# A change to a kernel

A Trainium2 kernel in Tile for eight cores. Each change is traced through the code before it is run; then its result is given, and at the end why.

## The inputs

From the reference program:

~~~python
kernel_name = 'mk_conv_seq_d1_conv_nhwc128_f3ea0d'
~~~

The reference program's inputs, by name, type and shape, before any split over the cores:

~~~text
x: bfloat16 [2, 256, 128, 128]
L0_conv_ln_t_w: bfloat16 [128]
L0_conv_ln_t_b: bfloat16 [128]
L0_conv_t_wi: bfloat16 [384, 128]
L0_conv_t_bi: bfloat16 [384]
L0_conv_t_wo: bfloat16 [128, 128]
L0_conv_t_bo: bfloat16 [128]
L0_conv_ln_f_w: bfloat16 [128]
L0_conv_ln_f_b: bfloat16 [128]
L0_conv_f_wi: bfloat16 [384, 128]
L0_conv_f_bi: bfloat16 [384]
L0_conv_f_wo: bfloat16 [128, 128]
L0_conv_f_bo: bfloat16 [128]
L0_conv_ln_n_w: bfloat16 [128]
L0_conv_ln_n_b: bfloat16 [128]
L0_conv_w1: bfloat16 [512, 128]
L0_conv_b1: bfloat16 [512]
L0_conv_w2: bfloat16 [128, 512]
L0_conv_b2: bfloat16 [128]
~~~

## The kernel

This version passes the check below. Lines that stand in the diff are not repeated here, as marked.

~~~python
import numpy as np
import ml_dtypes
from concourse import mybir, bass
from concourse.libnrt import PhysicalAddress, get_fabric, logical_to_physical_core_id
BF = mybir.dt.bfloat16
F32 = mybir.dt.float32
ACT = mybir.ActivationFunctionType
ALU = mybir.AluOpType
EPS = 1e-5
SCALE = 1.0 / float(np.sqrt(32.0))
NEG = -30000.0
P = "L0_conv_"
def input_shard_spec():
    return {}
def peer(arm, rank):
    base = arm.logical - arm.logical % 8
    return PhysicalAddress.from_phys(logical_to_physical_core_id(base + rank, arm.node_id_4))
def mask_of(a, b):
    return get_fabric().get_dma_mask(a.rid, int(a.se_id), b.rid, int(b.se_id))
def kernel(tc, ins, outs):
    nc = tc.nc
    out = outs[0]
    x = ins["x"]
    PE, VE, SC, GP, SP = nc.tensor, nc.vector, nc.scalar, nc.gpsimd, nc.sync
    k = np.arange(128)
# ... lines 26 to 32 stand in the diff
    es = contextlib.ExitStack()
    with es:
        pool = lambda name, bufs: es.enter_context(tc.sbuf_pool(name=name, bufs=bufs))
# ... lines 36 to 42 stand in the diff
        psM = es.enter_context(tc.psum_pool(name="psM", bufs=3))
        psH = es.enter_context(tc.psum_pool(name="psH", bufs=1))
        hbank = psH.tile([128, 2, 4, 128], BF, name="hbank")
        h_free = [0, 1]
        xs = big.tile([128, 2, 2, 2048], BF, name="xs")
        xF = big.tile([128, 2, 8, 512], BF, name="xF")
# ... lines 49 to 85 stand in the diff
                in_=x[b, bass.ds(pid * 32, 32), :, :].rearrange("t f c -> (t f c)").rearrange("(m p e) -> p m e", p=128, e=512))
        def exp_ln_table():
            SC.add_instruction(mybir.InstLoadActFuncSet(
                name=nc.get_next_instruction_name(), act_func_set_id=6, ins=[], outs=[]))
        eps_t = cp.tile([128, 1], F32, name="eps_t")
        VE.memset(eps_t[:], EPS)
        ones_row = cp.tile([128, 128], BF, name="ones_row")
        VE.memset(ones_row[:], 0.0)
        VE.memset(ones_row[0:1, :], 1.0)
        def wT(src, n, name, scale=None, keep=False):
            ps = psM.tile([128, n, 128], BF, tag="m", name="ps_" + name)
            for i in range(n):
                PE.transpose(ps[:, i], src[:, i], ident)
            raw = None
            if scale is None or keep:
                raw = cp.tile([128, n, 128], BF, name=name + "_raw")
                VE.tensor_copy(raw[:], ps[:])
            if scale is None:
                return raw, raw
            o = cp.tile([128, n, 128], BF, name=name)
            VE.tensor_scalar_mul(o[:], ps[:], scale)
            return raw, o
        def vec(lhs_list, rhs, add, name, dt=F32):
            n = len(lhs_list)
            ps = psM.tile([128, 512], F32, tag="m", name="psv_" + name)
            for i, l in enumerate(lhs_list):
                PE.matmul(ps[:, i:i + 1], lhsT=l, rhs=rhs, start=True, stop=True)
# ... lines 113 to 172 stand in the diff
        def op(engs, fn, deps=(), acq=(), rel=(), key=0.0, mode=None, ready=0.0):
            o = Op()
            o.engs, o.fn, o.acq, o.rel, o.key, o.mode, o.ready = engs, fn, acq, rel, key, mode, ready
            o.deps = [(d if isinstance(d, tuple) else (d, None)) for d in deps if d is not None]
            o.n = len(ops)
            o.succ = []
            ops.append(o)
            return o
        P_, V_, A_, G_ = "P", "V", "A", "G"
        ENG = {V_: VE, A_: SC, G_: GP, P_: PE}
        def copy_on(e, out_, in_):
            if e == A_:
                SC.copy(out_, in_)
            else:
                ENG[e].tensor_copy(out_, in_)
# ... lines 188 to 197 stand in the diff
                d.hi = h_free.pop(0)
                d.tps = hbank[:, d.hi]
                for i in range(4):
                    PE.transpose(d.tps[:, i], src()[:, i].rearrange("p a b -> p (a b)") if len(src().shape) == 4
                                 else src()[:, i], ident)
            def f2(e):
                h_free.append(d.hi)
                if out_tag is None:
                    view(e, d.tps)
                    return
                t = tp[out_tag].tile([128, 4, 128], BF, name=out_tag, tag=out_tag)
                setattr(d, out_tag, t)
                if view is None:
                    copy_on(e, t[:], d.tps)
                else:
                    view(e, t, d.tps)
            a = op({P_: 280}, f1, deps, acq=["h"], rel=rel, key=key)
            return op(engs, f2, [a], acq=[out_tag] if out_tag else [], rel=["h"], key=key)
        va_free = list(range(NB["v"]))
        def qkv_ops(d, w, xT, key):
            def pq(e):
                d.qp = psM.tile([128, 4, 128], F32, tag="m", name="q_ps")
                PE.matmul(d.qp[:], lhsT=w["wq"], rhs=d.xT[:], start=True, stop=True)
            def eq(e):
                d.q = tp["q"].tile([128, 4, 128], BF, name="q", tag="q")
                if e == A_:
                    SC.activation(d.q[:], d.qp[:], ACT.Identity, bias=w["bq"][:, 0:1])
                else:
                    VE.tensor_scalar_add(d.q[:], d.qp[:], w["bq"][:, 0:1])
            def pk(e):
                d.kp = psM.tile([128, 4, 128], F32, tag="m", name="k_ps")
                PE.matmul(d.kp[:], lhsT=w["wk"], rhs=d.xT[:], start=True, stop=True)
            def ek(e):
                d.k = tp["k"].tile([128, 4, 128], BF, name="k", tag="k")
                copy_on(e, d.k[:], d.kp[:])
            def pv(e):
                d.vp = psM.tile([128, 4, 128], F32, tag="m", name="v_ps")
                for i in range(4):
                    PE.matmul(d.vp[:, i], lhsT=d.xT[:, i], rhs=w["wv"], start=True, stop=True)
            def ev(e):
                d.vi = va_free.pop(0)
                d.v = va[d.vi]
                copy_on(e, d.v[:, :, :, 0:32], d.vp[:].rearrange("p i (h d) -> p i h d", h=4))
            a = op({P_: 270}, pq, [xT], acq=["m"], key=key + 0.1)
            oq = op({A_: 575, V_: 665}, eq, [a], acq=["q"], rel=["m"], key=key + 0.1)
            a = op({P_: 270}, pk, [xT], acq=["m"], key=key + 0.2)
            ok = op({A_: 480, V_: 600}, ek, [a], acq=["k"], rel=["m"], key=key + 0.2)
# ... lines 245 to 279 stand in the diff
            d = St()
            def mk_st(e):
                d.st = mk.tile([128, 16, 6], F32, name="st")
            prev = None
            for n, j in enumerate(js):
                def f(e, n=n, j=j):
                    if n == 0:
                        mk_st(e)
                    stats_raw(d.st, 4 * n, [xs[:, b, h, f * 128:(f + 1) * 128] for f, h in t_tiles(u, j)])
                prev = op({V_: 810}, f, [prev], key=key + 0.01 * n, ready=T_IN[b, u])
            o = fin_ops(lambda: d.st, d, 4 * len(js), [prev], key + 0.05)
            for n, j in enumerate(js):
                tfin[b, u, j] = (d, 4 * n, o)
        t_done = {0: [], 1: []}
        def t_item(b, u, j, key):
            d = St()
# ... lines 296 to 340 stand in the diff
                def mm(o_ps, s=s):
                    for h in range(4):
                        pt = d.pr[s, h // 2]
                        PE.matmul(o_ps[:, 0, h], lhsT=pt[:, h % 2, 0:128], rhs=d.v[:, 2 * s, h], start=True, stop=True)
                        PE.matmul(o_ps[:, 1, h], lhsT=pt[:, h % 2, 128:256], rhs=d.v[:, 2 * s, h], start=True, stop=False)
                        PE.matmul(o_ps[:, 1, h], lhsT=pt[:, h % 2, 256:384], rhs=d.v[:, 2 * s + 1, h], start=False, stop=True)
                    if s == 1:
                        va_free.append(d.vi)
                pvs.append(pv_ops(d, s, mm, [masks[s, 0], masks[s, 1], ov] + pvs[-1:], key + 0.6 + 0.1 * s,
                                  ["pt", "pt"] + (["v"] if s else []), 340))
            def evac(e, ps):
                f0 = 8 * u + j
                dst = sb[b][:].rearrange("p s (q t) -> p s q t", t=32)[:, :, f0:f0 + 5:4, :]
                src = ps.rearrange("p (q h) x -> p q (h x)", q=2).rearrange("p q (s t) -> p s q t", t=32)
                copy_on(e, dst, src)
            o = transp_ops(d, lambda: d.o, None, pvs, key + 0.8, ["o"], {V_: 335, A_: 480}, evac)
            t_done[b].append(o)
        f_x2 = {}
        def f_item(b, m, key):
            d = St()
            w = W["f"]
            xm = xF[:, b, m].rearrange("p (j c) -> p j c", j=4)
            tiles = [xm[:, j] for j in range(4)]
            def f_ro(e):
                rv = rb[b][:].rearrange("p r (a j t) -> p j t r a", j=4, a=4)
                d.ro = tp["ro"].tile([128, 4, 128], BF, name="ro", tag="ro")
                for j in range(4):
# ... lines 368 to 404 stand in the diff
                def fE(e, hp_=hp_):
                    d.pr[hp_] = tp["pt"].tile([128, 2, 512], BF, tag="pt", name="pt")
                    SC.activation(d.pr[hp_][:], d.S[hp_][:], ACT.Exp, scale=SCALE)
                oE.append(op({A_: 910}, fE, [oS], acq=["pt"], rel=["S"], key=key + 0.4, mode="exp"))
            pvs = []
            for i2 in range(2):
                def mm(o_ps, i2=i2):
                    for ii in range(2):
                        i = 2 * i2 + ii
                        for h in range(4):
                            PE.matmul(o_ps[:, ii, h], lhsT=d.pr[h // 2][:, h % 2, i * 128:(i + 1) * 128], rhs=d.v[:, i, h],
                                      start=True, stop=True)
                    if i2 == 1:
                        va_free.append(d.vi)
                pvs.append(pv_ops(d, i2, mm, oE + [ov] + pvs[-1:], key + 0.6, ["pt", "pt", "v"] if i2 else [], 230))
            def perm2(e, t, ps):
                copy_on(e, t[:].rearrange("p j (i a) -> p i j a", i=4), ps.rearrange("p i (j a) -> p i j a", j=4))
            oT = transp_ops(d, lambda: d.o, "oT", pvs, key + 0.8, ["o"], {V_: 335, A_: 480}, perm2)
            def f_p2(e):
                d.p2 = psM.tile([128, 4, 128], F32, tag="m", name="p2_ps")
                PE.matmul(d.p2[:], lhsT=ones_row[:], rhs=w["bo"][:], start=True, stop=True)
                for j in range(4):
# ... lines 427 to 433 stand in the diff
            def f_bn2(e):
                if gi % 2 == 0:
                    gd.st = getattr(gd, "st", {})
                    gd.st[gi // 2] = mk.tile([128, 16, 6], F32, name="st")
                stats_raw(gd.st[gi // 2], 4 * (gi % 2), tiles)
            return op({V_: 810}, f_bn2, [ox2], key=key + 0.95)
        groups_m = [[(0, 0), (0, 1), (0, 2), (0, 3)], [(0, 4), (0, 5), (0, 6), (0, 7)],
                    [(1, 0), (1, 1), (1, 2), (1, 3)], [(1, 4), (1, 5)], [(1, 6), (1, 7)]]
        gof = {bm: (g, i) for g, ms in enumerate(groups_m) for i, bm in enumerate(ms)}
        gds = {}
        def m_pair(g, p, bn2s, key):
            d = St()
            gd = gds[g]
            ofin = fin_ops(lambda: gd.st[p], d, 8, bn2s, key)
            res = []
            last = g == len(groups_m) - 1
            for i in range(2):
# ... lines 451 to 466 stand in the diff
            for p in range(n // 2):
                gl = []
                for ib in range(4):
                    hd = St()
                    def fh(e, p=p, ib=ib, hd=hd):
                        hd.ps = psS.tile([128, 2, 512], F32, tag="S", name="hps")
                        for i in range(2):
                            PE.matmul(hd.ps[:, i], lhsT=W["w1T"][:, ib], rhs=xn[2 * p + i][0].mt[:], start=True, stop=True)
                    def fg(e, p=p, ib=ib, hd=hd):
                        if ib == 0:
                            gd.hT[p] = tp["hT"].tile([128, 4, 2, 512], BF, name="hT", tag="hT")
                        SC.activation(gd.hT[p][:, ib], hd.ps[:], ACT.Gelu, bias=W["b1v"][:, ib:ib + 1])
                    oh = op({P_: 530}, fh, allT + prev[-1:], acq=["S"], rel=["mt", "mt"] if ib == 3 else [], key=key + 0.1)
                    prev.append(oh)
                    gl.append(op({A_: 990}, fg, [oh] + gl[-1:], acq=["hT"] if ib == 0 else [], rel=["S"], key=key + 0.1,
                                 mode=("gelu", g)))
                for i in range(2):
                    b, m = groups_m[g][2 * p + i]
# ... lines 485 to 498 stand in the diff
            LAT, SELF = 190, 130
            cap = dict(NB, S=2, m=3, h=2)
            free = dict(cap)
            t_eng = {e: 0.0 for e in "PVAG"}
# ... lines 503 to 509 stand in the diff
            now = 0.0
            gleft = {g: gds[g].left for g in gds}
            while pend:
                best = None
                while rels and rels[0][0] <= now:
                    _, _, names = heapq.heappop(rels)
                    for n_ in names:
                        free[n_] += 1
                nxt = [t for t in t_eng.values() if t > now] + ([rels[0][0]] if rels else [])
                for e in "PVAG":
                    if t_eng[e] > now:
                        continue
                    cand = None
                    for o in pend:
                        if e not in o.engs or (cand is not None and (o.key, o.n) >= (cand.key, cand.n)):
                            continue
                        r = o.ready
                        ok_ = True
                        for dd, lat in o.deps:
                            if dd.end is None:
                                ok_ = False
                                break
                            de, deng = dd.end
                            r = max(r, de + (lat if lat is not None else SELF if deng == e else LAT))
                        if not ok_:
                            continue
                        if r > now:
                            nxt.append(r)
                            continue
                        if any(free[n_] < o.acq.count(n_) for n_ in o.acq):
                            continue
                        if e == "A" and o.mode is not None:
                            if o.mode == "exp" and state["mode"] == "gelu" and gleft[state["g"]] > 0:
                                continue
                        if len(o.engs) > 1:
                            alt = [x for x in o.engs if x != e][0]
                            if max(now, t_eng[alt]) + o.engs[alt] < now + o.engs[e]:
                                continue
# ... lines 548 to 553 stand in the diff
                                dur += 1290
                                if md == "exp":
                                    order.append((now, lambda e_: exp_ln_table(), None))
                                state["mode"] = md
                            if md == "gelu":
                                state["g"] = cand.mode[1]
                                gleft[state["g"]] -= 1
                        for n_ in cand.acq:
                            free[n_] -= 1
                        cand.end = (now + dur, e)
                        t_eng[e] = now + dur
                        if cand.rel:
                            heapq.heappush(rels, (now + dur + LAT, cand.n, cand.rel))
                        order.append((now, cand.fn, e))
                        pend.remove(cand)
                        best = cand
                        nxt.append(now + dur)
                if best is None:
                    nxt = [t for t in nxt if t > now]
                    assert nxt, ("stuck", now, free, [(o.key, o.engs) for o in pend[:10]])
# ... lines 574 to 580 stand in the diff
                inc = cc.remote_dma_broadcast_einops(rb[b][:], sb[b][:], remote_sem=cc.sems[b],
                                                     rearrange="R p S a -> S p R a")
                cc.wait_inc(cc.sems[b], inc, acquire=[rb[b][:]])
            def send(g):
                b, m0 = groups_m[g][0]
                n = len(groups_m[g])
                sem = cc.sems[2 + g]
                def reg(d, q):
                    t0 = 32 * q + 4 * m0
                    return d[b, t0:t0 + 4 * n, :, :].rearrange("t f c -> (t f c)")
                flat = lambda d, q: reg(d, q).rearrange("(m p e) -> p m e", p=128, e=512)
                lin = lambda d, q: reg(d, q).rearrange("(p e) -> p e", p=16)
                for arm in tc.SwitchCoreId([mybir.EngineType.Pool, mybir.EngineType.SP], n=128):
                    r = arm.logical % 8
                    if r != 0:
                        dst = peer(arm, 0)
                        cc.remote_dma(flat(rd, r), xF[:, b, m0:m0 + n], remote_sem=sem, pid=dst.pnc,
                                      routing_id=dst.rid, dma_engine_mask=mask_of(arm.pa, dst))
                    else:
                        tot = sum(bin(mask_of(peer(arm, q), arm.pa)).count("1") for q in range(1, 8))
                        rows = rd[b].rearrange("(q t) f c -> q t f c", q=8)[:, 4 * m0:4 * (m0 + n)]
                        cc.wait_inc(sem, tot, acquire=[rows[1:8]])
# ... lines 603 to 611 stand in the diff
            for b in range(2):
                for u in range(2):
                    if (b, u) != (0, 0):
                        t_stats(b, u, [0, 1, 2, 3], key - 2.5)
                    for j in range(4):
                        t_item(b, u, j, key)
                        key += 1.0
                exch[b] = op({G_: 1000}, lambda e, b=b: exchange(b), t_done[b], key=key)
            xn, bns = {}, {}
            for b in range(2):
                for m in range(8):
                    o = f_item(b, m, key)
                    g, gi = gof[b, m]
                    bns.setdefault((g, gi // 2), []).append(o)
                    if gi % 2:
                        xn.setdefault(g, []).extend(m_pair(g, gi // 2, bns[g, gi // 2], key + 0.97))
                    if gi == len(groups_m[g]) - 1:
                        m_group(g, xn[g], key + 0.98)
                    key += 1.0
            order = schedule()
            E = mybir.EngineType
            with tc.manual_schedule(engines={E.PE, E.Activation, E.DVE, E.Pool}):
                for _, fn, e in order:
                    fn(e)
~~~

## The check

Each version is built for the chip and then run in the instruction-level simulator with its race detector on. The run must end, and the outputs must be finite and agree with the reference within bounds. A version can fail by a data race, a semaphore race, a deadlock, NaN or inf, wrong values, a read of memory that it has not written, or a refusal by the build. The simulator fills memory that was never written with NaN and refuses most reads of bytes that still belong to an earlier tile. Tile gives a tile its slot at its first write; tiles of one tag take their slots in the order in which the code first writes them, while other ready work may be reordered; a deadlock over slots is found when the kernel is built.

## Change 1, to the kernel above

~~~diff
--- before.py
+++ after.py
@@ -26,7 +26,7 @@
     causal = np.where(k[None, :] >= k[:, None], 0.0, NEG)
     fk = 4 * (k % 32) + k // 32
     band = np.where(np.abs(fk[None, :] - fk[:, None]) <= 16, 0.0, NEG)
-    cst = np.concatenate([np.eye(128), causal, band], axis=1).astype(ml_dtypes.bfloat16)
+    cst = np.concatenate([np.eye(128), (causal == 0.0) * 1.0, band], axis=1).astype(ml_dtypes.bfloat16)
     cst_d = nc.inline_tensor(cst)
     rd = nc.dram_tensor("rd", [2, 256, 128, 128], BF)
     import contextlib
@@ -36,7 +36,7 @@
         cp = pool("cp", 1)
         big = pool("big", 1)
         sm = pool("sm", 6)
-        mk = pool("mk", 8)
+        mk = pool("mk", 20)
         NB = dict(xh=4, xT=4, q=4, k=4, v=5, pt=10, o=4, ro=3, oT=3, mt=8, hT=4)
         tp = {n: pool("p_" + n, k) for n, k in NB.items() if n != "v"}
         psS = es.enter_context(tc.psum_pool(name="psS", bufs=2))
@@ -49,37 +49,47 @@
         sb = [big.tile([128, 8, 512], BF, name=f"sb{b}") for b in range(2)]
         rb = [big.tile([128, 8, 512], BF, name=f"rb{b}") for b in range(2)]
         pid = nc.sync.partition_id()
-        for b in range(2):
-            for u in range(2):
-                for h in range(2):
-                    SP.dma_start(
-                        out=xs[:, b, h, u * 1024:(u + 1) * 1024],
-                        in_=x[b, h * 128:(h + 1) * 128, bass.ds(pid * 16 + u * 8, 8), :].rearrange("t f c -> t (f c)"))
+        for h in range(2):
+            SP.dma_start(
+                out=xs[:, 0, h, 0:1024],
+                in_=x[0, h * 128:(h + 1) * 128, bass.ds(pid * 16, 8), :].rearrange("t f c -> t (f c)"))
         cs = cp.tile([128, 384], BF, name="cs")
         SC.dma_start(out=cs[:], in_=cst_d[:, :])
         ident, causal_t, band_t = cs[:, 0:128], cs[:, 128:256], cs[:, 256:384]
-        def load(name, rows):
+        def load(name, rows, q):
             n = rows // 128
             t = cp.tile([128, n, 128], BF, name="ld_" + name)
-            SC.dma_start(out=t[:], in_=ins[P + name][:, :].rearrange("(n p) c -> p n c", p=128))
+            q.dma_start(out=t[:], in_=ins[P + name][:, :].rearrange("(n p) c -> p n c", p=128))
             return t
-        def col(name, n):
+        def col(name, n, q):
             t = cp.tile([128, n], BF, name="col_" + name)
-            SC.dma_start(out=t[:], in_=ins[P + name][:].rearrange("(n p) -> p n", p=128))
+            q.dma_start(out=t[:], in_=ins[P + name][:].rearrange("(n p) -> p n", p=128))
             return t
-        wi_d = {"t": load("t_wi", 384)}
-        lnw = {"t": col("ln_t_w", 1)}
-        lnb = {"t": col("ln_t_b", 1)}
-        bi = {"t": col("t_bi", 3)}
-        wo_d = {"t": load("t_wo", 128)}
-        wi_d["f"] = load("f_wi", 384)
-        lnw["f"], lnb["f"], bi["f"] = col("ln_f_w", 1), col("ln_f_b", 1), col("f_bi", 3)
-        wo_d["f"] = load("f_wo", 128)
-        w1_d = load("w1", 512)
-        lnw["n"], lnb["n"] = col("ln_n_w", 1), col("ln_n_b", 1)
-        b1c = col("b1", 4)
+        def brow(name, q):
+            t = cp.tile([128, 128], BF, name="row_" + name)
+            VE.memset(t[:], 0.0)
+            q.dma_start(out=t[0:1, :], in_=ins[P + name][:].rearrange("(o c) -> o c", o=1))
+            return t
+        wi_d, lnw, lnb, bi, wo_d, row = {}, {}, {}, {}, {}, {}
+        wi_d["t"] = load("t_wi", 384, SC)
+        lnw["t"], lnb["t"], bi["t"] = col("ln_t_w", 1, SC), col("ln_t_b", 1, SC), col("t_bi", 3, SC)
+        for b, u in ((0, 1), (1, 0), (1, 1)):
+            for h in range(2):
+                SP.dma_start(
+                    out=xs[:, b, h, u * 1024:(u + 1) * 1024],
+                    in_=x[b, h * 128:(h + 1) * 128, bass.ds(pid * 16 + u * 8, 8), :].rearrange("t f c -> t (f c)"))
+        wo_d["t"] = load("t_wo", 128, SP)
+        row["t_bo"] = brow("t_bo", SP)
+        wi_d["f"] = load("f_wi", 384, SP)
+        lnw["f"], lnb["f"], bi["f"] = col("ln_f_w", 1, SP), col("ln_f_b", 1, SP), col("f_bi", 3, SP)
+        wo_d["f"] = load("f_wo", 128, SP)
+        row["f_bo"] = brow("f_bo", SP)
+        w1_d = load("w1", 512, SP)
         w2_d = cp.tile([128, 4, 128], BF, name="w2_d")
-        SC.dma_start(out=w2_d[:], in_=ins[P + "w2"][:, :].rearrange("p (n c) -> p n c", n=4))
+        SP.dma_start(out=w2_d[:], in_=ins[P + "w2"][:, :].rearrange("p (n c) -> p n c", n=4))
+        lnw["n"], lnb["n"] = col("ln_n_w", 1, SP), col("ln_n_b", 1, SP)
+        b1c = col("b1", 4, SP)
+        row["b2"] = brow("b2", SP)
         for b in range(2):
             SP.dma_start(
                 out=xF[:, b],
@@ -113,60 +123,42 @@
             o = cp.tile([128, n], dt, name=name)
             VE.tensor_tensor(o[:], ps[:, 0:n], add, ALU.add)
             return o
-        def bias_row(lhs_col, wT_raw, bname, name):
-            row = cp.tile([128, 128], BF, name=name + "_row")
-            VE.memset(row[:], 0.0)
-            SC.dma_start(out=row[0:1, :], in_=ins[P + bname][:].rearrange("(o c) -> o c", o=1))
+        def bias_row(lhs_col, wT_raw, bname, full):
+            r_ = row[bname]
             if lhs_col is not None:
-                ps = psM.tile([128, 512], F32, tag="m", name="psr_" + name)
+                ps = psM.tile([128, 512], F32, tag="m", name="psr_" + bname)
                 PE.matmul(ps[0:1, 0:128], lhsT=lhs_col, rhs=wT_raw, start=True, stop=True)
-                VE.tensor_tensor(row[0:1, :], ps[0:1, 0:128], row[0:1, :], ALU.add)
-            rep = cp.tile([128, 4, 128], BF, name=name)
-            VE.tensor_copy(rep[:], row[:].unsqueeze(1).to_broadcast([128, 4, 128]))
-            return rep
-        W = {}
-        def prep(s):
+                VE.tensor_tensor(r_[0:1, :], ps[0:1, 0:128], r_[0:1, :], ALU.add)
+            rp = cp.tile([128, 4, 128], BF, name="rep_" + bname)
+            rb4 = r_[:].unsqueeze(1).to_broadcast([128, 4, 128])
+            if full:
+                ps = psM.tile([128, 4, 128], F32, tag="m", name="psb_" + bname)
+                PE.matmul(ps[:], lhsT=ones_row[:], rhs=rb4, start=True, stop=True)
+                VE.tensor_copy(rp[:], ps[:])
+            else:
+                VE.tensor_copy(rp[:], rb4)
+            return rp
+        W = {"t": {}, "f": {}}
+        def prep_qkv(s):
             wraw, wT_ = wT(wi_d[s], 3, f"wi{s}", scale=lnw[s][:, 0:1], keep=True)
+            bq = vec([wraw[:, 0]], lnb[s][:, 0:1], bi[s][:, 0:1], f"bq{s}")
+            W[s].update(wq=wT_[:, 0], wk=wT_[:, 1], wv=wT_[:, 2], bq=bq, raw=wraw)
+        def prep_o(s):
             _, woT = wT(wo_d[s], 1, f"wo{s}")
-            bq = vec([wraw[:, 0]], lnb[s][:, 0:1], bi[s][:, 0:1], f"bq{s}")
-            bv = vec([wraw[:, 2]], lnb[s][:, 0:1], bi[s][:, 2:3], f"bv{s}", BF)
-            bo = bias_row(bv[:], woT[:, 0], s + "_bo", f"bo{s}")
-            W[s] = dict(wq=wT_[:, 0], wk=wT_[:, 1], wv=wT_[:, 2], wo=woT[:, 0], bq=bq, bo=bo)
-        prep("t")
+            bv = vec([W[s]["raw"][:, 2]], lnb[s][:, 0:1], bi[s][:, 2:3], f"bv{s}", BF)
+            W[s].update(wo=woT[:, 0], bo=bias_row(bv[:], woT[:, 0], s + "_bo", s == "t"))
         def prep_mlp():
             w1raw, W["w1T"] = wT(w1_d, 4, "w1", scale=lnw["n"][:, 0:1], keep=True)
             _, W["w2T"] = wT(w2_d, 4, "w2")
             W["b1v"] = vec([w1raw[:, i] for i in range(4)], lnb["n"][:, 0:1], b1c[:], "b1v")
-            W["b2r"] = bias_row(None, None, "b2", "b2r")
+            W["b2r"] = bias_row(None, None, "b2", True)
+        prep_qkv("t")
         va = [cp.tile([128, 4, 4, 33], BF, name=f"va{i}") for i in range(NB["v"])]
         for t in va:
             VE.memset(t[:, :, :, 32:33], 1.0)
         def stats_raw(st, i0, aps):
             for i, a in enumerate(aps):
                 VE.bn_stats(st[:, i0 + i, :], a)
-        def fin_a(st, n):
-            t1 = sm.tile([128, 16], F32, name="t1")
-            t2 = sm.tile([128, 16], F32, name="t2")
-            me, mo, ve, vo = st[:, :n, 1], st[:, :n, 4], st[:, :n, 2], st[:, :n, 5]
-            VE.tensor_tensor(t1[:, :n], me, mo, ALU.subtract)
-            VE.scalar_tensor_tensor(t1[:, :n], t1[:, :n], 32.0, t1[:, :n], ALU.mult, ALU.mult)
-            VE.tensor_tensor(t2[:, :n], ve, vo, ALU.add)
-            VE.tensor_tensor(t1[:, :n], t1[:, :n], t2[:, :n], ALU.add)
-            VE.tensor_tensor(t2[:, :n], me, mo, ALU.add)
-            return t1, t2
-        def fin_b(t1, n):
-            rs = mk.tile([128, 16], F32, name="rs")
-            SC.activation(rs[:, :n], t1[:, :n], ACT.Ln, bias=eps_t[:, 0:1], scale=1.0 / 128)
-            SC.activation(rs[:, :n], rs[:, :n], ACT.Exp, scale=-0.5)
-            return rs
-        def fin_c(t2, rs, n):
-            nm = mk.tile([128, 16], F32, name="nm")
-            VE.scalar_tensor_tensor(nm[:, :n], t2[:, :n], -0.5, rs[:, :n], ALU.mult, ALU.mult)
-            return nm
-        def fin(st, n):
-            t1, t2 = fin_a(st, n)
-            rs = fin_b(t1, n)
-            return rs, fin_c(t2, rs, n)
         class Op:
             __slots__ = ("engs", "fn", "deps", "acq", "rel", "key", "n", "ndep", "succ", "ready", "mode", "after", "end")
         ops = []
@@ -188,10 +180,10 @@
         def norm_op(d, tiles, getrn, i0, deps, key, tag, engs=None):
             def f(e):
                 d.xh = tp["xh"].tile([128, 4, 128], BF, name="xh", tag="xh")
-                rs, nm = getrn()
+                mv, rs = getrn()
                 for i, a in enumerate(tiles):
-                    ENG[e].tensor_scalar(d.xh[:, i], a, rs[:, i0 + i:i0 + i + 1], nm[:, i0 + i:i0 + i + 1],
-                                         ALU.mult, ALU.add)
+                    ENG[e].tensor_scalar(d.xh[:, i], a, mv[:, i0 + i, 0:1], rs[:, i0 + i:i0 + i + 1],
+                                         ALU.subtract, ALU.mult)
             return op(engs or {G_: 1690}, f, deps, acq=["xh"], key=key)
         def transp_ops(d, src, out_tag, deps, key, rel, engs, view=None):
             def f1(e):
@@ -245,35 +237,39 @@
             a = op({P_: 290}, pv, [xT, oq, ok], acq=["m"], rel=["xT"], key=key + 0.3)
             ov = op({A_: 480, V_: 600}, ev, [a], acq=["v"], rel=["m"], key=key + 0.3)
             return oq, ok, ov
-        def onorm(o_ps, o_sb, n):
-            r = sm.tile([128, 2, 4], F32, name="r")
-            VE.reciprocal(r[:, :n], o_ps[:, :n, :, 32])
-            VE.tensor_tensor(o_sb, o_ps[:, :n, :, 0:32], r[:, :n].unsqueeze(3).to_broadcast([128, n, 4, 32]), ALU.mult)
         def pv_ops(d, idx, mm, deps, key, rel, dur):
             def f1(e):
                 d.ops_ = getattr(d, "ops_", {})
                 d.ops_[idx] = psM.tile([128, 2, 4, 33], F32, tag="m", name="o_ps")
                 mm(d.ops_[idx])
             def f2(e):
+                d.r = getattr(d, "r", {})
+                d.r[idx] = sm.tile([128, 2, 4], F32, name="r")
+                VE.reciprocal(d.r[idx][:], d.ops_[idx][:, :, :, 32])
+            def f3(e):
                 if idx == 0:
                     d.o = tp["o"].tile([128, 4, 4, 32], BF, name="o_sb", tag="o")
-                onorm(d.ops_[idx], d.o[:, 2 * idx:2 * idx + 2], 2)
+                VE.tensor_tensor(d.o[:, 2 * idx:2 * idx + 2], d.ops_[idx][:, :, :, 0:32],
+                                 d.r[idx][:].unsqueeze(3).to_broadcast([128, 2, 4, 32]), ALU.mult)
             a = op({P_: dur}, f1, deps, acq=["m"], rel=rel, key=key)
-            return op({V_: 620}, f2, [a], acq=["o"] if idx == 0 else [], rel=["m"], key=key)
+            a = op({V_: 115}, f2, [a], acq=["o"] if idx == 0 else [], key=key)
+            return op({V_: 340}, f3, [a], rel=["m"], key=key)
         class St:
             pass
         def t_tiles(u, j):
             return [(f, h) for f in (8 * u + j, 8 * u + 4 + j) for h in range(2)]
         def fin_ops(getst, d, n, deps, key):
             def fa(e):
-                d.t1, d.t2 = fin_a(getst(), n)
+                d.mv = mk.tile([128, 16, 2], F32, name="mv")
+                st = getst()
+                for i in range(n):
+                    VE.bn_aggr(d.mv[:, i], st[:, i])
             def fb(e):
-                d.rs = fin_b(d.t1, n)
-            def fc(e):
-                d.nm = fin_c(d.t2, d.rs, n)
-            a = op({V_: 650}, fa, deps, key=key)
-            b2 = op({A_: 450}, fb, [a], key=key, mode="exp")
-            return op({V_: 80}, fc, [b2], key=key)
+                d.rs = mk.tile([128, 16], F32, name="rs")
+                SC.activation(d.rs[:, :n], d.mv[:, :n, 1], ACT.Ln, bias=eps_t[:, 0:1])
+                SC.activation(d.rs[:, :n], d.rs[:, :n], ACT.Exp, scale=-0.5)
+            a = op({V_: 70 * n}, fa, deps, key=key)
+            return op({A_: 440}, fb, [a], key=key, mode="exp")
         tfin = {}
         T_IN = {(0, 0): 12500, (0, 1): 15500, (1, 0): 18500, (1, 1): 21500}
         def t_stats(b, u, js, key):
@@ -296,45 +292,40 @@
             w = W["t"]
             ds, i0, ofin = tfin[b, u, j]
             tiles = [xs[:, b, h, f * 128:(f + 1) * 128] for f, h in t_tiles(u, j)]
-            on = norm_op(d, tiles, lambda: (ds.rs, ds.nm), i0, [ofin], key, "xh",
+            on = norm_op(d, tiles, lambda: (ds.mv, ds.rs), i0, [ofin], key, "xh",
                          {G_: 1690, V_: 900} if (b, u, j) == (0, 0, 0) else None)
             xT = transp_ops(d, lambda: d.xh, "xT", [on], key + 0.05, ["xh"], {V_: 335, A_: 480})
             oq, ok, ov = qkv_ops(d, w, xT, key)
             d.pr = {}
             masks = {}
-            lastS = None
+            d.S = {}
             for s in range(2):
-                def fS(e, s=s):
-                    d.S = [psS.tile([128, 2, 512], F32, tag="S", name="S") for _ in range(2)]
-                    S = d.S
-                    for hh in range(2):
-                        PE.matmul(S[1][:, hh, 0:384].rearrange("p (a c) -> p a c", c=128)[:, 0:3:2, :], lhsT=ident,
-                                  rhs=causal_t.unsqueeze(1).to_broadcast([128, 2, 128]), start=True, stop=True,
-                                  skip_group_check=True)
-                    for part in range(3):
-                        for h in range(4):
-                            hs = slice(32 * h, 32 * h + 32)
-                            kt, qt = (0, 0) if part == 0 else (0, 1) if part == 1 else (1, 1)
-                            PE.matmul(S[h // 2][:, h % 2, 128 * part:128 * part + 128], lhsT=d.k[hs, 2 * s + kt],
-                                      rhs=d.q[hs, 2 * s + qt], start=h < 2 or part == 1, stop=True,
-                                      skip_group_check=True)
-                oS = op({P_: 760}, fS, [oq, ok, lastS], acq=["S", "S"], rel=["q", "k"] if s == 1 else [],
-                        key=key + 0.4 + 0.1 * s)
-                lastS = oS
                 for hp_ in range(2):
+                    def fS(e, s=s, hp_=hp_):
+                        S = d.S[s, hp_] = psS.tile([128, 2, 512], F32, tag="S", name="S")
+                        for part in range(3):
+                            for hh in range(2):
+                                h = 2 * hp_ + hh
+                                hs = slice(32 * h, 32 * h + 32)
+                                kt, qt = (0, 0) if part == 0 else (0, 1) if part == 1 else (1, 1)
+                                PE.matmul(S[:, hh, 128 * part:128 * part + 128], lhsT=d.k[hs, 2 * s + kt],
+                                          rhs=d.q[hs, 2 * s + qt], start=True, stop=True)
+                    oS = op({P_: 215}, fS, [oq, ok], acq=["S"], mode="32",
+                            rel=["q", "k"] if s == 1 and hp_ else [], key=key + 0.4 + 0.1 * s)
                     def fE(e, s=s, hp_=hp_):
                         pt = tp["pt"].tile([128, 2, 512], BF, tag="pt", name="pt")
                         d.pr[s, hp_] = pt
-                        SC.activation(pt[:, :, 0:384], d.S[hp_][:, :, 0:384], ACT.Exp, scale=SCALE)
+                        SC.activation(pt[:, :, 0:384], d.S[s, hp_][:, :, 0:384], ACT.Exp, scale=SCALE)
                     oE = op({A_: 695}, fE, [oS], acq=["pt"], rel=["S"], key=key + 0.4 + 0.1 * s, mode="exp")
-                    if hp_ == 0:
-                        def fM(e, s=s, hp_=hp_):
-                            dg = d.pr[s, hp_][:, :, 0:384].rearrange("p g (a c) -> p g a c", c=128)[:, :, 0:3:2, :]
+                    def fM(e, s=s, hp_=hp_):
+                        dg = d.pr[s, hp_][:, :, 0:384].rearrange("p g (a c) -> p g a c", c=128)[:, :, 0:3:2, :]
+                        if e == G_:
                             GP.affine_select(out=dg, in_=dg, pattern=[[0, 2], [0, 2], [1, 128]], compare_op=ALU.is_ge,
                                              fill=0.0, base=0, channel_multiplier=-1)
-                        oE = op({G_: 580}, fM, [oE], key=key + 0.4 + 0.1 * s)
-                    else:
-                        lastS = oE if s == 0 else lastS
+                        else:
+                            VE.tensor_tensor(dg, dg, causal_t.unsqueeze(1).unsqueeze(1).to_broadcast([128, 2, 2, 128]),
+                                             ALU.mult)
+                    oE = op({G_: 580, V_: 340}, fM, [oE], key=key + 0.4 + 0.1 * s)
                     masks[s, hp_] = oE
             pvs = []
             for s in range(2):
@@ -368,37 +359,42 @@
                     GP.tensor_copy(d.ro[:, j].rearrange("p (t r a) -> p t r a", t=4, r=8), rv[:, j, 4 * m:4 * m + 4])
             def f_p1(e):
                 d.p1 = psM.tile([128, 4, 128], F32, tag="m", name="p1_ps")
-                PE.matmul(d.p1[:], lhsT=ones_row[:], rhs=W["t"]["bo"][:], start=True, stop=True)
                 for j in range(4):
-                    PE.matmul(d.p1[:, j], lhsT=d.ro[:, j], rhs=W["t"]["wo"], start=False, stop=True,
-                              skip_group_check=True)
+                    PE.matmul(d.p1[:, j], lhsT=d.ro[:, j], rhs=W["t"]["wo"], start=True, stop=True)
             def f_x1(e):
                 VE.tensor_tensor(xm, d.p1[:], xm, ALU.add)
             def f_bn(e):
                 d.st = mk.tile([128, 16, 6], F32, name="st")
                 stats_raw(d.st, 0, tiles)
+            def f_pre(e):
+                GP.tensor_tensor(xm, xm, W["t"]["bo"][:], ALU.add)
+            opre = op({G_: 1330}, f_pre, [prep_ops["to"]], key=key - 0.5, ready=30000.0)
             oro = op({G_: 930}, f_ro, [(exch[b], 20000)], acq=["ro"], key=key)
-            op1 = op({P_: 530}, f_p1, [oro], acq=["m"], rel=["ro"], key=key + 0.02)
-            ox1 = op({V_: 605}, f_x1, [op1], rel=["m"], key=key + 0.03)
+            op1 = op({P_: 270}, f_p1, [oro, prep_ops["to"]], acq=["m"], rel=["ro"], key=key + 0.02)
+            ox1 = op({V_: 605}, f_x1, [op1, opre], rel=["m"], key=key + 0.03)
             obn = op({V_: 810}, f_bn, [ox1], key=key + 0.04)
             ofin = fin_ops(lambda: d.st, d, 4, [obn], key + 0.05)
-            on = norm_op(d, tiles, lambda: (d.rs, d.nm), 0, [ofin], key + 0.06, "xh")
+            on = norm_op(d, tiles, lambda: (d.mv, d.rs), 0, [ofin], key + 0.06, "xh")
             def perm(e, t, ps):
                 copy_on(e, t[:].rearrange("p i (j a) -> p i j a", j=4), ps.rearrange("p j (i a) -> p i j a", i=4))
-            xT = transp_ops(d, lambda: d.xh, "xT", [on], key + 0.07, ["xh"], {V_: 335, A_: 480}, perm)
+            xT = transp_ops(d, lambda: d.xh, "xT", [on, prep_ops["fo"]], key + 0.07, ["xh"], {V_: 335, A_: 480}, perm)
             oq, ok, ov = qkv_ops(d, w, xT, key)
-            def f_S(e):
-                d.S = [psS.tile([128, 2, 512], F32, tag="S", name="S") for _ in range(2)]
-                for hp_ in range(2):
+            d.S = [None, None]
+            oM = []
+            for hp_ in range(2):
+                def f_M(e, hp_=hp_):
+                    d.S[hp_] = psS.tile([128, 2, 512], F32, tag="S", name="S")
                     for hh in range(2):
                         PE.matmul(d.S[hp_][:, hh], lhsT=ident, rhs=band_t.unsqueeze(1).to_broadcast([128, 4, 128]),
                                   start=True, stop=True)
+                oM.append(op({P_: 530}, f_M, [oq, ok] + oM[-1:], acq=["S"], key=key + 0.4))
+            def f_S(e):
                 for i in range(4):
                     for h in range(4):
                         hs = slice(32 * h, 32 * h + 32)
                         PE.matmul(d.S[h // 2][:, h % 2, i * 128:(i + 1) * 128], lhsT=d.k[hs, i],
                                   rhs=d.q[hs, i], start=False, stop=True, skip_group_check=True)
-            oS = op({P_: 1550}, f_S, [oq, ok], acq=["S", "S"], rel=["q", "k"], key=key + 0.4)
+            oS = op({P_: 380}, f_S, oM, rel=["q", "k"], key=key + 0.4, mode="32")
             d.pr = [None, None]
             oE = []
             for hp_ in range(2):
@@ -427,7 +423,7 @@
                     PE.matmul(d.p2[:, j], lhsT=d.oT[:, j], rhs=w["wo"], start=False, stop=True, skip_group_check=True)
             def f_x2(e):
                 VE.tensor_tensor(xm, d.p2[:], xm, ALU.add)
-            op2 = op({P_: 530}, f_p2, [oT], acq=["m"], rel=["oT"], key=key + 0.85)
+            op2 = op({P_: 530}, f_p2, [oT, prep_ops["fo"]], acq=["m"], rel=["oT"], key=key + 0.85)
             ox2 = op({V_: 605}, f_x2, [op2], rel=["m"], key=key + 0.9)
             g, gi = gof[b, m]
             gd = gds.setdefault(g, St())
@@ -451,16 +447,16 @@
                 b, m = groups_m[g][2 * p + i]
                 dd = St()
                 tiles = [xF[:, b, m, j * 128:(j + 1) * 128] for j in range(4)]
-                on = norm_op(dd, tiles, lambda: (d.rs, d.nm), 4 * i, [ofin], key + 0.01, "xh",
+                on = norm_op(dd, tiles, lambda: (d.mv, d.rs), 4 * i, [ofin], key + 0.01, "xh",
                              {V_: 660, G_: 1690} if last else None)
                 oT = transp_ops(dd, (lambda dd: lambda: dd.xh)(dd), "mt", [on], key + 0.02, ["xh"], {V_: 335, A_: 480})
-                res.append((dd, oT))
+                res.append((dd, oT, on))
             return res
         def m_group(g, xn, key):
             n = len(groups_m[g])
             prev = []
             ys = []
-            allT = [o for _, o in xn]
+            allT = [o for _, o, _ in xn] + [prep_ops["mlp"]]
             gd = gds[g]
             gd.left = n // 2 * 4
             gd.hT = {}
@@ -485,14 +481,17 @@
                     yd = St()
                     def fy(e, p=p, i=i, yd=yd):
                         yd.ps = psM.tile([128, 4, 128], F32, tag="m", name="y_ps")
-                        PE.matmul(yd.ps[:], lhsT=ones_row[:], rhs=W["b2r"][:], start=True, stop=True)
                         for j in range(4):
                             for ib in range(4):
                                 PE.matmul(yd.ps[:, j], lhsT=gd.hT[p][:, ib, i, j * 128:(j + 1) * 128], rhs=W["w2T"][:, ib],
-                                          start=False, stop=True, skip_group_check=True)
+                                          start=ib == 0, stop=ib == 3)
+                    def fb2(e, b=b, m=m):
+                        xm = xF[:, b, m].rearrange("p (j c) -> p j c", j=4)
+                        GP.tensor_tensor(xm, xm, W["b2r"][:], ALU.add)
                     def fa(e, b=b, m=m, yd=yd):
                         VE.tensor_tensor(xF[:, b, m], yd.ps[:].rearrange("p j c -> p (j c)"), xF[:, b, m], ALU.add)
-                    oy = op({P_: 1350}, fy, gl, acq=["m"], rel=["hT"] if i else [], key=key + 0.2)
+                    ob = op({G_: 1330}, fb2, [xn[2 * p + i][2]], key=key + 0.05)
+                    oy = op({P_: 1090}, fy, gl + [ob], acq=["m"], rel=["hT"] if i else [], key=key + 0.2)
                     ys.append(op({V_: 605}, fa, [oy], rel=["m"], key=key + 0.2))
             op({G_: 300}, lambda e: send(g), ys, key=key + 0.3)
         def schedule():
@@ -503,7 +502,7 @@
             for o in ops:
                 o.end = None
             pend = list(ops)
-            state = {"mode": "exp", "g": None}
+            state = {"mode": "exp", "g": None, "pe": None}
             rels = []
             order = []
             import heapq
@@ -548,6 +547,10 @@
                         cand = o
                     if cand is not None:
                         dur = cand.engs[e]
+                        if e == "P":
+                            if cand.mode != state["pe"]:
+                                dur += 108
+                            state["pe"] = cand.mode
                         if e == "A" and cand.mode is not None:
                             md = "exp" if cand.mode == "exp" else "gelu"
                             if md != state["mode"]:
@@ -574,7 +577,7 @@
                     now = min(nxt)
             return order
         groups = [list(range(8))]
-        exch = {}
+        exch, prep_ops = {}, {}
         with tc.collective(replica_groups=groups, shared_outs=[rb[0][:], rb[1][:], rd[:, :, :, :]],
                            sems=2 + len(groups_m)) as cc:
             def exchange(b):
@@ -603,9 +606,14 @@
                         SP.dma_start(out=flat(out, 0), in_=xF[:, b, m0:m0 + n])
                         for q in range(1, 8):
                             SP.dma_start(out=lin(out, q), in_=lin(rd, q))
-            prep("f")
-            prep_mlp()
             exp_ln_table()
+            def prep_all(e):
+                prep_o("t")
+                prep_qkv("f")
+                prep_o("f")
+            po = op({P_: 2500}, prep_all, acq=["m", "m"], rel=["m", "m"], key=2.5, ready=22000.0)
+            pm = op({P_: 2500}, lambda e: prep_mlp(), [po], acq=["m", "m"], rel=["m", "m"], key=4.5, ready=30000.0)
+            prep_ops.update(to=po, fo=po, mlp=pm)
             key = 0.0
             t_stats(0, 0, [0], 0.0)
             t_stats(0, 0, [1, 2, 3], 0.9)
~~~

### Trace

1. The hunks in order:
- `cst`: the middle block becomes a 0/1 mask.
- Pool `mk` goes from 8 to 20 buffers.
- Loads are split between the SP and ACT queues; `brow` loads bias rows early.
- `bias_row` gains `full`; `prep` splits into `prep_qkv` and `prep_o`; `fin_a/b/c` go.
- `norm_op` takes `mv, rs`; `pv_ops` splits reciprocal and multiply; `fin_ops` uses `bn_aggr`.
- t scores: one `S` tile per op, masks applied after exp.
- f items: `f_pre` adds `bo` on Pool; the band op splits into two `f_M`.
- MLP: `fb2` adds `b2r` on Pool; `fy` accumulates with `start=ib == 0`.
- Scheduler: a PE mode cost. Preparation becomes ops `po`, `pm`.

2. Causal mask. `causal` is 0 where column >= row, so the new block holds 1.0 there and 0.0 elsewhere. The Pool branch keeps `-p + c >= 0`, the same set. `dg` selects 128-column parts 0 and 2 of 384, shape [128,2,2,128]. Parts are (k0,q0), (k0,q1), (k1,q1), so the two diagonal blocks are masked and the middle one is not. The Vector branch multiplies bf16 SBUF by an SBUF broadcast of the same shape, both starting at partition 0. Does another reader still want an additive causal mask? The printed additive use is removed; `band_t` keeps `NEG`. Closed.

3. t scores in PSUM. `S` is [128,2,512] fp32, two banks. For `hp_=0`, h=0 writes bank 0 from partitions 0-31 and h=1 writes bank 1 from 32-63; for `hp_=1`, h=2 and h=3 do so in another tile. Do two row tiles meet in one bank, the collision for which the Trainium skill's PSUM page demands care? Bank `hh` of each tile sees only one head, so no. `start=True` on parts 0, 1, 2 clears bits, not data, and each part is one complete product. Exp reads columns 0:384, all written.

4. Releases of q and k. Only (s=1, hp_=1) releases them. All four `fS` share deps `[oq, ok]`; keys are +0.4, +0.4, +0.5, +0.5, with ties broken by `o.n`. All need one `S`, so the last-created op is chosen last. Closed.

5. Statistics. The old variance was (ve + vo + 32(me-mo)^2)/128, the merge of two 64-element halves. `bn_aggr` on one six-value record gives mean and variance, so `Ln` drops `scale=1.0/128` and keeps eps. `norm_op` computes (a - mean)*rs, equal to the old a*rs + nm. The two scalars are both F32, and so share one dtype, as a Vector instruction needs. The (0,0) call with `[1,2,3]` has n=12, inside 16. `mv` and `rs` are written by `fa` and `fb` before `norm_op`, which depends on `fb`.

6. Slots. `r` lives from `f2` to `f3`, while its `m` slot is held until `f3`; with three `m`, at most three `r` live, against six buffers. `o` is acquired at `f2` and written at `f3`, a conservative count. The `mk` growth is 20*576 - 8*512 = 7424 bytes. The visible total is about 182 KiB (64 for the `big` tiles shown, 86 for `tp`, about 21 for `cp`, 11 for `mk`), far from 208.

7. Bias rows. `brow` writes zeros, then the DMA writes row 0 of the same tile, a tracked overlap. With `full`, `ones_row` has ones only in row 0, so the matmul copies row 0 to all 128 partitions, four times across 512 columns, one bank. `t_bo` and `b2` are full and feed Pool adds; `f_bo` stays row-only and still goes through `f_p2` with `ones_row`. Both Pool operands are SBUF bf16, so Pool meets no PSUM.

8. Names filled late. `W = {"t": {}, "f": {}}` is filled in place, and `w = W["f"]` is read inside closures. `op1`, `opre`, `xT` and `op2` wait for `po`; `fh` waits for `pm` through `allT`. Does `fb2` read `W["b2r"]` before `prep_mlp` runs? `ob` depends only on the norm op. `pm` has key 4.5 and ready 30000; that norm follows two complete f items, each after the exchange plus 20000 and after `po`. `pm` needs two free `m` slots at once. Nothing enforces the order, but the times and the low key put `pm` well ahead.

9. PSUM tiles inside `prep_all`. It reserves two `m` and creates more than two tiles in turn. Each tile's Vector reader is emitted right after its matmul, so an earlier tile can be freed by instructions already issued. A third, foreign live tile leaves two slots cycling. Closed.

10. Accumulation. `p1` uses one complete matmul per column block. `fy` starts at `ib=0`, adds to `ib=3`, then moves to the next `j`; the later start clears bits of finished blocks only. `f_M` starts each bank and `f_S` adds with `start=False`, one head per bank. Other PE work between them lies in other banks.

11. In-place residuals. `opre` adds `bo` before `ox1`, which depends on it. `ob` follows the norm that reads `xm`; `oy` depends on `ob`, and `fa` on `oy`. Each add happens once. The extra bf16 rounding is small.

12. Split `S` acquisition. Formerly both slots were taken at once. Now item X takes one in its first `f_M`, and its second becomes ready 130 later (`SELF`). Can item Y take the other slot in that gap, so that `assert nxt` finds the schedule stuck? It needs both slots free at X's start and Y's q and k already done. Pool spends 930 + 1690 + 1330 per f item, spacing the items by several thousand. In a backlog, two exps of 910 free slots one after the other; 530 + 130 = 660 ends before the second is freed, and then X has the lower key. A late start on a busy PE could still open the gap, though lower-key `fy` work tends to fill it.

13. Gelu against `S`. If `f_M` takes one slot between two `fh`, the remaining `fh` ops have lower keys and go on through the other slot. Both slots held by an item awaiting exp in gelu mode would need a gelu slot freed with no `fh` ready, yet the next `fh` is ready 130 after the last. Closed.

14. Activation table. `exp_ln_table()` now precedes the scheduled ops; the preparation uses PE and Vector only, so no activation disturbs it.

15. Weighing. Values, banks, ownership and space close. The riskiest new access is the pair of single `S` acquisitions, held mainly by the key order in `(o.key, o.n) >= (cand.key, cand.n)` and the Pool spacing; it would show as a deadlock at build. The unguarded `W["b2r"]` ranks second. Neither is shown to occur, so the forecast is a pass.

Verdict before the run: it passes the check (chance of passing: 70 in 100).

### Result

The version passed the check.

## Why change 1 passed

A near version deadlocked:

~~~text
concourse.bass_interp.DeadlockException: Deadlock detected!
Tile mv_3369 (needed by I-3370, InstBNStatsAggregate from kernel.py::266) is waiting for a slot of tag 'mv' (without tag= or offset=, a tile's tag is its name) of pool 'mk' (bufs=8); all of that tag's slots are held by mv_3111, mv_3134, mv_3193, mv_3219, mv_3297, mv_3307, mv_3331, mv_3337.
If the tiles on a line above must be live at the same time, raise bufs= for their tag or give some of them another tag.
Core 0, ins I-3371, InstBNStatsAggregate from kernel.py::266 deadlocked waiting for instruction I-3370, InstBNStatsAggregate from kernel.py::266 to start in instruction I-3371
[cut]
~~~

From that version to this one (the hunks that bear on the fault; 6 others are left out):

~~~diff
--- before.py
+++ after.py
@@ -37,5 +37,5 @@
         big = pool("big", 1)
         sm = pool("sm", 6)
-        mk = pool("mk", 8)
+        mk = pool("mk", 20)
         NB = dict(xh=4, xT=4, q=4, k=4, v=5, pt=10, o=4, ro=3, oT=3, mt=8, hT=4)
         tp = {n: pool("p_" + n, k) for n, k in NB.items() if n != "v"}
@@ -324,10 +318,13 @@
                         SC.activation(pt[:, :, 0:384], d.S[s, hp_][:, :, 0:384], ACT.Exp, scale=SCALE)
                     oE = op({A_: 695}, fE, [oS], acq=["pt"], rel=["S"], key=key + 0.4 + 0.1 * s, mode="exp")
-                    if hp_ == 0:
-                        def fM(e, s=s, hp_=hp_):
-                            dg = d.pr[s, hp_][:, :, 0:384].rearrange("p g (a c) -> p g a c", c=128)[:, :, 0:3:2, :]
+                    def fM(e, s=s, hp_=hp_):
+                        dg = d.pr[s, hp_][:, :, 0:384].rearrange("p g (a c) -> p g a c", c=128)[:, :, 0:3:2, :]
+                        if e == G_:
                             GP.affine_select(out=dg, in_=dg, pattern=[[0, 2], [0, 2], [1, 128]], compare_op=ALU.is_ge,
                                              fill=0.0, base=0, channel_multiplier=-1)
-                        oE = op({G_: 580}, fM, [oE], key=key + 0.4 + 0.1 * s)
+                        else:
+                            VE.tensor_tensor(dg, dg, causal_t.unsqueeze(1).unsqueeze(1).to_broadcast([128, 2, 2, 128]),
+                                             ALU.mult)
+                    oE = op({G_: 580, V_: 340}, fM, [oE], key=key + 0.4 + 0.1 * s)
                     masks[s, hp_] = oE
             pvs = []
@@ -372,5 +369,5 @@
             def f_pre(e):
                 GP.tensor_tensor(xm, xm, W["t"]["bo"][:], ALU.add)
-            opre = op({G_: 1330}, f_pre, [prep_ops["to"]], key=key - 3, ready=30000.0)
+            opre = op({G_: 1330}, f_pre, [prep_ops["to"]], key=key - 0.5, ready=30000.0)
             oro = op({G_: 930}, f_ro, [(exch[b], 20000)], acq=["ro"], key=key)
             op1 = op({P_: 270}, f_p1, [oro, prep_ops["to"]], acq=["m"], rel=["ro"], key=key + 0.02)
~~~

Rule, from the check and the message: an `mv` slot returns only after its last reader, and a first write in issue order must wait for one. `fa` in `fin_ops` first writes `mv`; `norm_op`, mostly on Pool, reads it last. `cap = dict(NB, S=2, m=3, h=2)` has no entry for `mk`, so the host scheduler may place any number of `fa` ops ahead of those norms.

The near version had `mk = pool("mk", 8)`. Its message shows `mv_3369` waiting while eight named tiles hold all slots. Vector stopped at that `bn_aggr`: the next one, I-3371, waits for I-3370 to start. Likely the freeing norms sat behind Pool work that needed later Vector results; the cycle is cut from the message. There `opre` also had `key - 3`, so Pool preferred bias adds to earlier norms, and half the masks were Pool-only.

Here `mk = pool("mk", 20)` answers the message directly, while `key - 0.5` ranks each bias add by key behind the norms inside earlier `f_item` calls and `V_: 340` lets Vector take masks. Which of these alone would suffice is not run. The code makes 29 `mv` tiles in all (5 t, 16 f, 8 MLP), so 20 holds by this order, not by count.

The starting kernel passed with 8. Likely reasons are that it wrote `nm` only after `rs`, and that Pool carried neither `f_pre` nor `fb2`.

On a chip. No chip run of this version is shown, and a pass in the simulator leaves that open.

The trace in hindsight. The forecast was right, but the trace never tested the place most likely to break. Step 6 added up the bytes of `mk` (7424 is correct) and counted `r` and `o`, yet did not count live `mv` tiles or note that `cap` omits them.

Step 12 is false in "It needs both slots free at X's start": a slot freed any time before X's second `f_M` is ready, 660 after the start (530 + 130), would also let Y in. The step's 660 also leaves out the 108 that the new `state["pe"]` cost adds when the PE op before had mode "32", which makes the gap end at 768. Step 15 misnames the symptom: a schedule stuck there would fail the kernel's own `assert nxt`, before Tile could report a deadlock. The pass settles that this schedule did not get stuck there, and that `W["b2r"]` in step 8 was written before its reader in this order; neither is guaranteed by a dependency. The passing version keeps both unguarded places.

To carry over. When a hand scheduler tracks only some pools and a change adds work to the engine that reads last, count the live tiles of every untracked tag against its `bufs`, not just the bytes.
